# A change to a kernel

A Trainium2 kernel in raw Bass. Each change is traced through the code before it is run; then its result is given, and at the end why.

## The inputs

From the reference program:

~~~python
kernel_name = 'mk_lm_tower_d1_tok_ids1024_r4_de65ca'
~~~

The reference program's inputs, by name, type and shape:

~~~text
x: int32 [128, 128]
L0_tok_weight: float32 [32000, 256]
L0_attn_W_qkv: float32 [256, 768]
L0_attn_qn_w: float32 [256]
L0_attn_kn_w: float32 [256]
L0_attn_W_out: float32 [256, 256]
L0_attn_b_out: float32 [256]
L0_ffn_w_gate: int32 [768, 256]
L0_ffn_w_up: int32 [768, 256]
L0_ffn_w_down: int32 [256, 768]
~~~

## The kernel

This version passes the check below.

~~~python
from contextlib import ExitStack
import concourse.bass as bass
from concourse import mybir
ALU = mybir.AluOpType
ACT = mybir.ActivationFunctionType
F32 = mybir.dt.float32
F16 = mybir.dt.float16
BF16 = mybir.dt.bfloat16
I32 = mybir.dt.int32
U32 = mybir.dt.uint32
AX_X = mybir.AxisListType.X
P = 128
TILES = 2
BLOCK = 32
HEAD = 16
W_SCALE = 256.0
MAX_VAL = 448.0
MIN_POW = 2.0 ** -6
TO_ULP = 1.5 * 2.0 ** 20
EXPONENT = 0x7F800000
INT8 = 127.0
EPS_LN = 1e-5
EPS_RMS = 1e-6
EPS_DEN = 1e-6
class Group:
    def __init__(self, pair, offset):
        self.pair, self.offset = pair, offset
    def plus(self, n):
        return Group(self.pair, self.offset + n)
    @property
    def slot(self):
        return self.offset % 2
    def past(self, n):
        return not isinstance(self.pair, int) or self.offset >= n
    def count(self, per, done=0):
        return self.pair * (2 * per) + (self.offset * per + done)
    def slot_count(self, per, done=0):
        return self.pair * per + (self.offset // 2 * per + done)
def lm_tower(nc, tokens, table, w_qkv, qn_w, kn_w, norm_cols, w_out, b_out, w_gate, w_up, w_down, out):
    N, B = tokens.shape
    VOCAB, D = table.shape
    HID = w_gate.shape[1]
    NG = B // TILES
    C = D // P
    J = HID // P
    NB = TILES * D // BLOCK
    HC = P // HEAD
    TOK = TILES * P
    KVW = P + HC
    assert N == P and D == 256 and TILES == 2 and B % TILES == 0 and HID % P == 0
    ctx = ExitStack()
    with ctx:
        def sb(name, shape, dt):
            return ctx.enter_context(nc.sbuf_tensor(name, shape, dt))
        def ps(name, shape):
            return ctx.enter_context(nc.psum_tensor(name, shape, F32))
        def sem(name):
            return ctx.enter_context(nc.semaphore(name))
        idx_all = sb("idx_all", [P, B], I32)
        wqkv_f = sb("wqkv_f", [P, C, 3 * D], F32)
        wqkv_h = sb("wqkv_h", [P, C, 3 * D], F16)
        wqkv_l = sb("wqkv_l", [P, C, 3 * D], F16)
        wout_f = sb("wout_f", [P, C, D], F32)
        wout_h = sb("wout_h", [P, C, D], F16)
        wout_l = sb("wout_l", [P, C, D], F16)
        gate_i = sb("gate_i", [P, C, HID], I32)
        up_i = sb("up_i", [P, C, HID], I32)
        down_i = sb("down_i", [P, J, D], I32)
        gate_w = sb("gate_w", [P, C, HID], F16)
        up_w = sb("up_w", [P, C, HID], F16)
        down_w = sb("down_w", [P, J, D], F16)
        norm_row = sb("norm_row", [P, 2, D], F32)
        sign_row = sb("sign_row", [P, 2, D], F32)
        norm_col = sb("norm_col", [P, 2, C], F32)
        norm_abs = sb("norm_abs", [P, C], F32)
        norm_neg = sb("norm_neg", [P, C], F32)
        bias3 = sb("bias3", [3, D], F32)
        bias_hi = sb("bias_hi", [3, D], BF16)
        bias_mid = sb("bias_mid", [3, D], BF16)
        bias_lo = sb("bias_lo", [3, D], BF16)
        bias_r1 = sb("bias_r1", [3, D], F32)
        bias_r2 = sb("bias_r2", [3, D], F32)
        bias_s = sb("bias_s", [3, 3, D], F32)
        bias_parts = sb("bias_parts", [3, D], BF16)
        ones3 = sb("ones3", [3, P], BF16)
        ident = sb("ident", [P, P], F32)
        ones_col = sb("ones_col", [P, 1], F32)
        heads = sb("heads", [P, HC, HEAD], F32)
        kv_mask = sb("kv_mask", [P, C, P], F32)
        sum_mask = sb("sum_mask", [P, C, HC], F32)
        minus_half = sb("minus_half", [P, TILES], F32)
        plus_half = sb("plus_half", [P, TILES], F32)
        eps_ln = sb("eps_ln", [P, TILES], F32)
        eps_k = sb("eps_k", [P, TILES], F32)
        idx_now = sb("idx_now", [P, 2, TILES], I32)
        raw = sb("raw", [P, 2, TILES * D], F32)
        amax = sb("amax", [P, NB], F32)
        scale = sb("scale", [P, 2, NB], F32)
        inv_scale = sb("inv_scale", [P, NB], F32)
        xs = sb("xs", [P, TILES * D], F32)
        pow2 = sb("pow2", [P, TILES * D], F32)
        magic = sb("magic", [P, TILES * D], F32)
        shifted = sb("shifted", [P, TILES * D], F32)
        grid = sb("grid", [P, TILES * D], F32)
        h0 = sb("h0", [P, 2, TILES * D], F32)
        stats1 = sb("stats1", [P, TILES, 6], F32)
        mv1 = sb("mv1", [P, TILES, 2], F32)
        var1 = sb("var1", [P, TILES], F32)
        rstd1 = sb("rstd1", [P, TILES], F32)
        xn = sb("xn", [P, TILES * D], F32)
        x_h = sb("x_h", [P, C, TOK], F16)
        x_l = sb("x_l", [P, C, TOK], F16)
        sq_junk = sb("sq_junk", [P, TILES, D], F32)
        k_ssq = sb("k_ssq", [P, TILES], F32)
        k_var = sb("k_var", [P, TILES], F32)
        k_relu = sb("k_relu", [P, TILES, D], F32)
        v_aug = sb("v_aug", [P, TILES, C, P + 1], F32)
        q_relu = sb("q_relu", [P, C, TOK], F32)
        q_sq = sb("q_sq", [P, C, TOK], F32)
        q_var = sb("q_var", [P, TILES], F32)
        q_eps = sb("q_eps", [P, TILES], F32)
        kv = sb("kv", [P, TILES, C, KVW], F32)
        den = sb("den", [P, TILES, C, HC], F32)
        rec = sb("rec", [P, TILES, C, HC], F32)
        on = sb("on", [P, TILES, D], F32)
        o_h = sb("o_h", [P, C, TOK], F16)
        o_l = sb("o_l", [P, C, TOK], F16)
        h1 = sb("h1", [P, 2, TILES * D], F32)
        stats2 = sb("stats2", [P, TILES, 6], F32)
        mv2 = sb("mv2", [P, TILES, 2], F32)
        var2 = sb("var2", [P, TILES], F32)
        rstd2 = sb("rstd2", [P, TILES], F32)
        yn = sb("yn", [P, TILES * D], F32)
        y_h = sb("y_h", [P, C, TOK], F16)
        y_l = sb("y_l", [P, C, TOK], F16)
        sg = sb("sg", [P, 2, TOK], F32)
        hid = sb("hid", [P, 2, TOK], F32)
        hid_h = sb("hid_h", [P, J, TOK], F16)
        hid_l = sb("hid_l", [P, J, TOK], F16)
        result = sb("result", [P, 2, TILES * D], F32)
        ps_t = ps("ps_t", [P, C, TOK])
        ps_k = [ps(f"ps_k{t}", [P, 2 * D]) for t in range(TILES)]
        ps_q = ps("ps_q", [P, 2 * D])
        ps_s = ps("ps_s", [P, 2 * D])
        ps_g = [ps(f"ps_g{b}", [P, 2, TOK]) for b in range(2)]
        ps_d = ps("ps_d", [P, TILES, D])
        ps_kv = [ps_s, ps_k[0]]
        ps_o = [ps_s, ps_k[1]]
        small_landed = sem("small_landed")
        wqkv_landed = sem("wqkv_landed")
        wout_landed = sem("wout_landed")
        ffn_landed = sem("ffn_landed")
        idx_landed = sem("idx_landed")
        set_pool = sem("set_pool")
        set_dve = sem("set_dve")
        attn_ready = sem("attn_ready")
        ffn_w_ready = sem("ffn_w_ready")
        idx_staged = sem("idx_staged")
        rows_landed = [[sem(f"rows_landed_{s}{t}") for t in range(TILES)] for s in range(2)]
        amax_done = sem("amax_done")
        scale_done = sem("scale_done")
        inv_done = sem("inv_done")
        xs_done = sem("xs_done")
        pow2_done = sem("pow2_done")
        magic_done = sem("magic_done")
        shifted_done = sem("shifted_done")
        grid_done = sem("grid_done")
        h0_done = sem("h0_done")
        stats1_done = sem("stats1_done")
        mv1_done = sem("mv1_done")
        var1_done = sem("var1_done")
        rstd1_done = sem("rstd1_done")
        xn_done = sem("xn_done")
        xt_done = sem("xt_done")
        xh_done = sem("xh_done")
        xl_done = sem("xl_done")
        kvp_done = sem("kvp_done")
        q_done = sem("q_done")
        ssq_done = sem("ssq_done")
        kr_done = sem("kr_done")
        kvar_done = sem("kvar_done")
        beta_done = sem("beta_done")
        v_done = sem("v_done")
        qr_done = sem("qr_done")
        qsq_done = sem("qsq_done")
        qss_done = sem("qss_done")
        qvar_done = sem("qvar_done")
        qeps_done = sem("qeps_done")
        kvps_done = sem("kvps_done")
        kv_done = sem("kv_done")
        o_done = sem("o_done")
        den_done = sem("den_done")
        rec_done = sem("rec_done")
        on_done = sem("on_done")
        ot_done = sem("ot_done")
        oh_done = sem("oh_done")
        ol_done = sem("ol_done")
        proj_done = sem("proj_done")
        h1_done = sem("h1_done")
        stats2_done = sem("stats2_done")
        mv2_done = sem("mv2_done")
        var2_done = sem("var2_done")
        rstd2_done = sem("rstd2_done")
        yn_done = sem("yn_done")
        yt_done = sem("yt_done")
        yh_done = sem("yh_done")
        yl_done = sem("yl_done")
        gu_done = sem("gu_done")
        sg_done = sem("sg_done")
        hid_done = sem("hid_done")
        hh_done = sem("hh_done")
        hl_done = sem("hl_done")
        down_done = sem("down_done")
        res_done = sem("res_done")
        stored = [sem(f"stored_{s}") for s in range(2)]
        out_v = out.rearrange("(g t p) d -> g p t d", t=TILES, p=P)
        blocks = lambda ap: ap.rearrange("p (b e) -> p b e", e=BLOCK)
        def spread(ap):
            return ap.unsqueeze(2).to_broadcast([P, NB, BLOCK])
        FIRST_LOOP, LAST_LOOP = 3, NG - 4
        PAIRS = (LAST_LOOP - FIRST_LOOP + 1) // 2
        def run(eng, step):
            for g in range(-3, FIRST_LOOP):
                step(Group(0, g), True, g + 2 >= 0, g + 1 >= 0, g >= 0, g >= 1)
            with eng.Fori(0, PAIRS) as pair:
                for o in range(2):
                    step(Group(pair, FIRST_LOOP + o), True, True, True, True, True)
            for g in range(FIRST_LOOP + 2 * PAIRS, NG + 1):
                step(Group(0, g), g + 3 < NG, g + 2 < NG, g + 1 < NG, g < NG, True)
        block = ctx.enter_context(nc.Block())
        @block.sync
        def _(sp):
            sp.dma_start(idx_all[:, :], tokens).then_inc(idx_landed, 16)
            sp.dma_start(norm_row[:, 0, :], qn_w.partition_broadcast(P)).then_inc(small_landed, 16)
            sp.dma_start(norm_row[:, 1, :], kn_w.partition_broadcast(P)).then_inc(small_landed, 16)
            sp.dma_start(norm_col[:, :, :], norm_cols).then_inc(small_landed, 16)
            sp.dma_start(bias3[:, :], b_out.partition_broadcast(3)).then_inc(small_landed, 16)
            sp.dma_start(wqkv_f[:, :, :], w_qkv.rearrange("(c p) n -> p c n", p=P)).then_inc(wqkv_landed, 16)
            sp.dma_start(wout_f[:, :, :], w_out.rearrange("(c p) n -> p c n", p=P)).then_inc(wout_landed, 16)
            sp.dma_start(gate_i[:, :, :], w_gate.rearrange("(c p) n -> p c n", p=P)).then_inc(ffn_landed, 16)
            sp.dma_start(up_i[:, :, :], w_up.rearrange("(c p) n -> p c n", p=P)).then_inc(ffn_landed, 16)
            sp.dma_start(down_i[:, :, :], w_down.rearrange("(j p) n -> p j n", p=P)).then_inc(ffn_landed, 16)
            def step(g, load, quant, attn, ffn, tail):
                if tail:
                    f = g.plus(-1)
                    sp.wait_ge(res_done, f.count(1, 1))
                    row = f.count(1)
                    src = result[:, f.slot, :].rearrange("p (t d) -> p t d", t=TILES)
                    if isinstance(row, int):
                        dst = out_v[row]
                    else:
                        dst = out_v[bass.ds(row, 1)].rearrange("g p t d -> (g p) t d")
                    sp.dma_start(dst, src).then_inc(stored[f.slot], 16)
            run(sp, step)
            for s in range(2):
                sp.wait_ge(stored[s], 16 * (NG // 2))
        @block.gpsimd
        def _(pool):
            pool.memset(ident[:, :], 0.0).then_inc(set_pool, 1)
            pool.memset(heads[:, :, :], 1.0).then_inc(set_pool, 1)
            pool.memset(ones3[:, :], 1.0).then_inc(set_pool, 1)
            pool.memset(ones_col[:, :], 1.0).then_inc(set_pool, 1)
            pool.memset(minus_half[:, :], -0.5).then_inc(set_pool, 1)
            pool.memset(plus_half[:, :], 0.5).then_inc(set_pool, 1)
            pool.memset(eps_ln[:, :], EPS_LN).then_inc(set_pool, 1)
            pool.memset(eps_k[:, :], EPS_RMS * W_SCALE ** 2).then_inc(set_pool, 1)
            pool.wait_ge(set_pool, 8)
            pool.affine_select(out=ident[:, :], in_=ident[:, :], compare_op=ALU.not_equal, fill=1.0,
                               base=0, pattern=[[-1, P]], channel_multiplier=1).then_inc(set_pool, 1)
            pool.affine_select(out=heads[:, :, :], in_=heads[:, :, :], compare_op=ALU.is_ge, fill=0.0,
                               base=0, pattern=[[-HEAD, HC], [0, HEAD]], channel_multiplier=1).then_inc(set_pool, 1)
            pool.wait_ge(set_pool, 10)
            pool.affine_select(out=heads[:, :, :], in_=heads[:, :, :], compare_op=ALU.is_ge, fill=0.0,
                               base=HEAD - 1, pattern=[[HEAD, HC], [0, HEAD]], channel_multiplier=-1).then_inc(set_pool, 1)
            pool.wait_ge(idx_landed, 16)
            def step(g, load, quant, attn, ffn, tail):
                n, q, a, f = g.plus(3), g.plus(2), g.plus(1), g
                def low_part(j):
                    pool.wait_ge(hh_done, f.count(J, j + 1))
                    pool.tensor_tensor(hid_l[:, j, :], hid[:, j % 2, :], hid_h[:, j, :],
                                       ALU.subtract).then_inc(hl_done, 1)
                if load:
                    cols = n.count(TILES)
                    if isinstance(cols, int):
                        src = idx_all[:, cols:cols + TILES]
                    else:
                        src = idx_all[:, bass.ds(cols, TILES)]
                    for t in range(TILES):
                        if n.past(2):
                            pool.wait_ge(rows_landed[n.slot][t], n.slot_count(16))
                    pool.tensor_copy(idx_now[:, n.slot, :], src).then_inc(idx_staged, 1)
                if ffn:
                    pool.wait_ge(mv2_done, f.count(TILES, TILES))
                    pool.tensor_tensor(var2[:, :], mv2[:, :, 1], eps_ln[:, :], ALU.add).then_inc(var2_done, 1)
                    pool.wait_ge(var2_done, f.count(1, 1))
                    if f.past(1):
                        pool.wait_ge(yn_done, f.count(TILES))
                    pool.tensor_tensor(rstd2[:, :], var2[:, :], minus_half[:, :], ALU.pow).then_inc(rstd2_done, 1)
                if load:
                    pool.wait_ge(idx_staged, n.count(1, 1))
                    if n.past(2):
                        pool.wait_ge(xs_done, n.count(1, -1))
                if quant:
                    pool.wait_ge(inv_done, q.count(1, 1))
                    if q.past(1):
                        pool.wait_ge(pow2_done, q.count(1))
                        pool.wait_ge(shifted_done, q.count(1))
                    pool.tensor_tensor(blocks(xs[:, :]), blocks(raw[:, q.slot, :]), spread(inv_scale[:, :]),
                                       ALU.mult).then_inc(xs_done, 1)
                if attn:
                    pool.wait_ge(ssq_done, a.count(TILES, TILES))
                    pool.tensor_tensor(k_var[:, :], k_ssq[:, :], eps_k[:, :], ALU.add).then_inc(kvar_done, 1)
                    pool.wait_ge(kvar_done, a.count(1, 1))
                    if a.past(1):
                        pool.wait_ge(kvps_done, a.count(TILES))
                    pool.tensor_tensor(v_aug[:, :, :, P], k_var[:, :].unsqueeze(2).to_broadcast([P, TILES, C]),
                                       minus_half[:, 0:1].unsqueeze(2).to_broadcast([P, TILES, C]),
                                       ALU.pow).then_inc(beta_done, 1)
                if load:
                    for t in range(TILES):
                        pool.indirect_dma_start(
                            raw[:, n.slot, t * D:(t + 1) * D], None, table,
                            bass.IndirectOffsetOnAxis(ap=idx_now[:, n.slot, t:t + 1].bitcast(U32), axis=0),
                        ).then_inc(rows_landed[n.slot][t], 16)
                if quant:
                    pool.wait_ge(magic_done, q.count(1, 1))
                    pool.tensor_tensor(shifted[:, :], xs[:, :], magic[:, :], ALU.add).then_inc(shifted_done, 1)
                if ffn:
                    low_part(0)
                if attn:
                    pool.wait_ge(qvar_done, a.count(1, 1))
                    if a.past(1):
                        pool.wait_ge(den_done, a.count(TILES))
                    pool.tensor_tensor(q_eps[:, :], q_var[:, :], plus_half[:, :], ALU.pow).then_inc(qeps_done, 1)
                if quant:
                    pool.wait_ge(shifted_done, q.count(1, 1))
                    pool.tensor_tensor(grid[:, :], shifted[:, :], magic[:, :], ALU.subtract).then_inc(grid_done, 1)
                if ffn:
                    low_part(1)
                if quant:
                    pool.wait_ge(grid_done, q.count(1, 1))
                    if q.past(2):
                        pool.wait_ge(h1_done, q.count(1, -1))
                    pool.tensor_tensor(blocks(h0[:, q.slot, :]), blocks(grid[:, :]), spread(scale[:, q.slot, :]),
                                       ALU.mult).then_inc(h0_done, 1)
                if ffn:
                    low_part(2)
                    low_part(3)
                if quant:
                    pool.wait_ge(mv1_done, q.count(TILES, TILES))
                    pool.tensor_tensor(var1[:, :], mv1[:, :, 1], eps_ln[:, :], ALU.add).then_inc(var1_done, 1)
                    pool.wait_ge(var1_done, q.count(1, 1))
                    if q.past(1):
                        pool.wait_ge(xn_done, q.count(TILES))
                    pool.tensor_tensor(rstd1[:, :], var1[:, :], minus_half[:, :], ALU.pow).then_inc(rstd1_done, 1)
                if ffn:
                    low_part(4)
                    low_part(5)
            run(pool, step)
        @block.scalar
        def _(act):
            act.wait_ge(ffn_landed, 48)
            act.activation(gate_w[:, :, :], gate_i[:, :, :], ACT.Copy).then_inc(ffn_w_ready, 1)
            act.activation(up_w[:, :, :], up_i[:, :, :], ACT.Copy).then_inc(ffn_w_ready, 1)
            act.activation(down_w[:, :, :], down_i[:, :, :], ACT.Copy).then_inc(ffn_w_ready, 1)
            def step(g, load, quant, attn, ffn, tail):
                a, f = g.plus(1), g
                def k_square(t):
                    act.wait_ge(kvp_done, a.count(TILES, t + 1))
                    act.activation(sq_junk[:, t, :], ps_k[t][:, 0:D], ACT.Square, scale=D ** -0.5,
                                   accum_out=k_ssq[:, t:t + 1]).then_inc(ssq_done, 1)
                def k_relu_tile(t):
                    if a.past(1):
                        act.wait_ge(kvps_done, a.count(TILES, t + 1 - TILES))
                    act.activation(k_relu[:, t, :], ps_k[t][:, 0:D], ACT.Relu).then_inc(kr_done, 1)
                def v_tile(t):
                    act.wait_ge(beta_done, a.count(1, 1))
                    act.activation(v_aug[:, t, :, 0:P], ps_k[t][:, D:2 * D].rearrange("p (c e) -> p c e", c=C),
                                   ACT.Copy, scale=v_aug[:, t, 0, P:P + 1]).then_inc(v_done, 1)
                def hidden(j):
                    act.wait_ge(gu_done, f.count(J, j + 1))
                    if f.past(1) or j >= 2:
                        act.wait_ge(hid_done, f.count(J, j + 1 - 2))
                    act.activation(sg[:, j % 2, :], ps_g[j % 2][:, 0, :], ACT.Silu,
                                   scale=1.0 / INT8).then_inc(sg_done, 1)
                def high_part(j):
                    act.wait_ge(hid_done, f.count(J, j + 1))
                    if f.past(1):
                        act.wait_ge(down_done, f.count(J, j + 1 - J))
                    act.activation(hid_h[:, j, :], hid[:, j % 2, :], ACT.Copy).then_inc(hh_done, 1)
                if attn:
                    act.wait_ge(xt_done, a.count(1, 1))
                    if a.past(1):
                        act.wait_ge(q_done, a.count(1))
                    act.activation(x_h[:, :, :], ps_t[:, :, :], ACT.Copy).then_inc(xh_done, 1)
                    k_square(0)
                    k_relu_tile(0)
                    k_square(1)
                if ffn:
                    act.wait_ge(yt_done, f.count(1, 1))
                    if f.past(1):
                        act.wait_ge(gu_done, f.count(J))
                    act.activation(y_h[:, :, :], ps_t[:, :, :], ACT.Copy).then_inc(yh_done, 1)
                if attn:
                    k_relu_tile(1)
                    v_tile(0)
                    v_tile(1)
                    act.wait_ge(q_done, a.count(1, 1))
                    if a.past(1):
                        act.wait_ge(o_done, a.count(TILES))
                    act.activation(q_relu[:, :, :], ps_q[:, :].rearrange("p (c n) -> p c n", c=C),
                                   ACT.Relu).then_inc(qr_done, 1)
                if ffn:
                    hidden(0)
                if attn:
                    if a.past(1):
                        act.wait_ge(qss_done, a.count(1))
                    act.activation(q_sq[:, :, :], ps_q[:, :].rearrange("p (c n) -> p c n", c=C),
                                   ACT.Square).then_inc(qsq_done, 1)
                if ffn:
                    high_part(0)
                    hidden(1)
                    high_part(1)
                    hidden(2)
                    high_part(2)
                    hidden(3)
                if attn:
                    act.wait_ge(ot_done, a.count(1, 1))
                    if a.past(1):
                        act.wait_ge(proj_done, a.count(1))
                    act.activation(o_h[:, :, :], ps_t[:, :, :], ACT.Copy).then_inc(oh_done, 1)
                if ffn:
                    high_part(3)
                    hidden(4)
                    high_part(4)
                    hidden(5)
                    high_part(5)
            run(act, step)
        @block.vector
        def _(dve):
            done = [0]
            def chain(ins):
                done[0] += 1
                ins.then_inc(set_dve, 1)
                dve.wait_ge(set_dve, done[0])
            dve.wait_ge(small_landed, 64)
            chain(dve.tensor_scalar(sign_row[:, :, :], norm_row[:, :, :], 0.0, 2.0 * W_SCALE, ALU.is_ge, ALU.mult))
            chain(dve.tensor_scalar(sign_row[:, :, :], sign_row[:, :, :], -W_SCALE, None, ALU.add))
            chain(dve.tensor_tensor(norm_abs[:, :], norm_col[:, 0, :], norm_col[:, 1, :], ALU.mult))
            chain(dve.tensor_scalar(norm_neg[:, :], norm_abs[:, :], -1.0, None, ALU.mult))
            chain(dve.tensor_tensor(norm_abs[:, :], norm_abs[:, :], norm_neg[:, :], ALU.max))
            dve.wait_ge(wqkv_landed, 16)
            for c in range(C):
                chain(dve.tensor_tensor(wqkv_f[:, c, 0:2 * D], wqkv_f[:, c, 0:2 * D],
                                        sign_row[:, :, :].rearrange("p a d -> p (a d)"), ALU.mult))
                chain(dve.tensor_scalar(wqkv_f[:, c, 2 * D:3 * D], wqkv_f[:, c, 2 * D:3 * D], W_SCALE, None, ALU.mult))
            chain(dve.tensor_copy(wqkv_h[:, :, :], wqkv_f[:, :, :]))
            chain(dve.tensor_tensor(wqkv_l[:, :, :], wqkv_f[:, :, :], wqkv_h[:, :, :], ALU.subtract))
            dve.wait_ge(wout_landed, 16)
            chain(dve.tensor_scalar(wout_f[:, :, :], wout_f[:, :, :], W_SCALE, None, ALU.mult))
            chain(dve.tensor_copy(wout_h[:, :, :], wout_f[:, :, :]))
            chain(dve.tensor_tensor(wout_l[:, :, :], wout_f[:, :, :], wout_h[:, :, :], ALU.subtract))
            dve.wait_ge(set_pool, 11)
            for c in range(C):
                chain(dve.tensor_scalar(kv_mask[:, c, :], heads[:, :, :].rearrange("p h e -> p (h e)"),
                                        norm_abs[:, c:c + 1], None, ALU.mult))
                chain(dve.tensor_scalar(sum_mask[:, c, :], heads[:, :, 0], norm_abs[:, c:c + 1], None, ALU.mult))
            chain(dve.tensor_scalar(bias3[:, :], bias3[:, :], W_SCALE ** 2, None, ALU.mult))
            chain(dve.tensor_copy(bias_hi[:, :], bias3[:, :]))
            chain(dve.tensor_tensor(bias_r1[:, :], bias3[:, :], bias_hi[:, :], ALU.subtract))
            chain(dve.tensor_copy(bias_mid[:, :], bias_r1[:, :]))
            chain(dve.tensor_tensor(bias_r2[:, :], bias_r1[:, :], bias_mid[:, :], ALU.subtract))
            chain(dve.tensor_copy(bias_lo[:, :], bias_r2[:, :]))
            chain(dve.tensor_scalar(bias_s[:, 0, :], bias_hi[:, :], ident[0:3, 0:1], None, ALU.mult))
            chain(dve.scalar_tensor_tensor(bias_s[:, 1, :], bias_mid[:, :], ident[0:3, 1:2], bias_s[:, 0, :],
                                           ALU.mult, ALU.add))
            dve.scalar_tensor_tensor(bias_parts[:, :], bias_lo[:, :], ident[0:3, 2:3], bias_s[:, 1, :],
                                     ALU.mult, ALU.add).then_inc(attn_ready, 1)
            def step(g, load, quant, attn, ffn, tail):
                n, q, a, f, b = g.plus(3), g.plus(2), g.plus(1), g, g.plus(-1)
                def hidden(j):
                    dve.wait_ge(sg_done, f.count(J, j + 1))
                    if f.past(1) or j >= 2:
                        dve.wait_ge(hl_done, f.count(J, j + 1 - 2))
                    dve.scalar_tensor_tensor(hid[:, j % 2, :], ps_g[j % 2][:, 1, :], 0.5 / INT8, sg[:, j % 2, :],
                                             ALU.mult, ALU.mult).then_inc(hid_done, 1)
                def kv_out(t):
                    dve.wait_ge(kvps_done, a.count(TILES, t + 1))
                    if a.past(1):
                        dve.wait_ge(o_done, a.count(TILES, t + 1 - TILES))
                    src = ps_kv[t][:, 0:C * (P + 1)].rearrange("p (c e) -> p c e", c=C)
                    dve.tensor_tensor(kv[:, t, :, 0:P], src[:, :, 0:P], kv_mask[:, :, :], ALU.mult).then_inc(kv_done, 1)
                    dve.tensor_tensor(kv[:, t, :, P:KVW], src[:, :, P:P + 1].to_broadcast([P, C, HC]),
                                      sum_mask[:, :, :], ALU.mult).then_inc(kv_done, 1)
                def normalise(t):
                    dve.wait_ge(o_done, a.count(TILES, t + 1))
                    dve.wait_ge(qeps_done, a.count(1, 1))
                    src = ps_o[t][:, 0:C * KVW].rearrange("p (c e) -> p c e", c=C)
                    dve.tensor_scalar(den[:, t, :, :], src[:, :, P:KVW], q_eps[:, t:t + 1], None,
                                      ALU.add).then_inc(den_done, 1)
                    dve.wait_ge(den_done, a.count(TILES, t + 1))
                    dve.reciprocal(rec[:, t, :, :], den[:, t, :, :]).then_inc(rec_done, 1)
                    dve.wait_ge(rec_done, a.count(TILES, t + 1))
                    if a.past(1):
                        dve.wait_ge(ot_done, a.count(1))
                    dve.tensor_tensor(on[:, t, :].rearrange("p (c h e) -> p c h e", c=C, h=HC),
                                      src[:, :, 0:P].rearrange("p c (h e) -> p c h e", h=HC),
                                      rec[:, t, :, :].unsqueeze(3).to_broadcast([P, C, HC, HEAD]),
                                      ALU.mult).then_inc(on_done, 1)
                if ffn:
                    dve.wait_ge(proj_done, f.count(1, 1))
                    dve.scalar_tensor_tensor(h1[:, f.slot, :], ps_q[:, :], W_SCALE ** -2, h0[:, f.slot, :],
                                             ALU.mult, ALU.add).then_inc(h1_done, 1)
                if attn:
                    dve.wait_ge(xh_done, a.count(1, 1))
                    dve.tensor_tensor(x_l[:, :, :], ps_t[:, :, :], x_h[:, :, :], ALU.subtract).then_inc(xl_done, 1)
                if ffn:
                    dve.wait_ge(h1_done, f.count(1, 1))
                    for t in range(TILES):
                        dve.bn_stats(stats2[:, t, :], h1[:, f.slot, t * D:(t + 1) * D]).then_inc(stats2_done, 1)
                    if f.past(1):
                        dve.wait_ge(var2_done, f.count(1))
                    dve.wait_ge(stats2_done, f.count(TILES, TILES))
                if quant:
                    dve.wait_ge(scale_done, q.count(1, 1))
                    if q.past(1):
                        dve.wait_ge(xs_done, q.count(1))
                    dve.reciprocal(inv_scale[:, :], scale[:, q.slot, :]).then_inc(inv_done, 1)
                if ffn:
                    for t in range(TILES):
                        dve.bn_aggr(mv2[:, t, :], stats2[:, t, :]).then_inc(mv2_done, 1)
                if tail:
                    dve.wait_ge(down_done, b.count(J, J))
                    if b.past(2):
                        dve.wait_ge(stored[b.slot], b.slot_count(16))
                    dve.scalar_tensor_tensor(result[:, b.slot, :], ps_d[:, :, :].rearrange("p t d -> p (t d)"),
                                             2.0 / INT8, h1[:, b.slot, :], ALU.mult, ALU.add).then_inc(res_done, 1)
                if ffn:
                    dve.wait_ge(rstd2_done, f.count(1, 1))
                    for t in range(TILES):
                        dve.tensor_scalar(yn[:, t * D:(t + 1) * D], h1[:, f.slot, t * D:(t + 1) * D],
                                          mv2[:, t, 0:1], rstd2[:, t:t + 1], ALU.subtract,
                                          ALU.mult).then_inc(yn_done, 1)
                if quant:
                    dve.wait_ge(xs_done, q.count(1, 1))
                    dve.tensor_scalar(pow2[:, :].bitcast(I32), xs[:, :].bitcast(I32), EXPONENT, None,
                                      ALU.bitwise_and).then_inc(pow2_done, 1)
                    dve.wait_ge(pow2_done, q.count(1, 1))
                    if q.past(1):
                        dve.wait_ge(grid_done, q.count(1))
                    dve.tensor_scalar(magic[:, :], pow2[:, :], MIN_POW, TO_ULP, ALU.max, ALU.mult).then_inc(magic_done, 1)
                if ffn:
                    dve.wait_ge(yh_done, f.count(1, 1))
                    dve.tensor_tensor(y_l[:, :, :], ps_t[:, :, :], y_h[:, :, :], ALU.subtract).then_inc(yl_done, 1)
                    hidden(0)
                if attn:
                    kv_out(0)
                    kv_out(1)
                if ffn:
                    hidden(1)
                if attn:
                    dve.wait_ge(qss_done, a.count(1, 1))
                    dve.tensor_scalar(q_var[:, :], ps_q[:, 0:TILES], EPS_DEN ** 2 / D,
                                      EPS_DEN ** 2 * EPS_RMS * W_SCALE ** 2, ALU.mult, ALU.add).then_inc(qvar_done, 1)
                    normalise(0)
                    normalise(1)
                if ffn:
                    hidden(2)
                if load:
                    for t in range(TILES):
                        dve.wait_ge(rows_landed[n.slot][t], n.slot_count(16, 16))
                    dve.tensor_reduce(amax[:, :], blocks(raw[:, n.slot, :]), AX_X, ALU.max,
                                      apply_absolute_value=True).then_inc(amax_done, 1)
                if ffn:
                    hidden(3)
                if attn:
                    dve.wait_ge(oh_done, a.count(1, 1))
                    dve.tensor_tensor(o_l[:, :, :], ps_t[:, :, :], o_h[:, :, :], ALU.subtract).then_inc(ol_done, 1)
                if quant:
                    dve.wait_ge(h0_done, q.count(1, 1))
                    for t in range(TILES):
                        dve.bn_stats(stats1[:, t, :], h0[:, q.slot, t * D:(t + 1) * D]).then_inc(stats1_done, 1)
                    dve.wait_ge(stats1_done, q.count(TILES, TILES))
                if load:
                    dve.wait_ge(amax_done, n.count(1, 1))
                    if n.past(2):
                        dve.wait_ge(h0_done, n.count(1, -1))
                    dve.tensor_scalar(scale[:, n.slot, :], amax[:, :], 1.0 / MAX_VAL, 2.0 ** -126, ALU.mult,
                                      ALU.max).then_inc(scale_done, 1)
                if quant:
                    for t in range(TILES):
                        dve.bn_aggr(mv1[:, t, :], stats1[:, t, :]).then_inc(mv1_done, 1)
                if ffn:
                    hidden(4)
                    hidden(5)
                if quant:
                    dve.wait_ge(rstd1_done, q.count(1, 1))
                    if q.past(1):
                        dve.wait_ge(xt_done, q.count(1))
                    for t in range(TILES):
                        dve.tensor_scalar(xn[:, t * D:(t + 1) * D], h0[:, q.slot, t * D:(t + 1) * D],
                                          mv1[:, t, 0:1], rstd1[:, t:t + 1], ALU.subtract,
                                          ALU.mult).then_inc(xn_done, 1)
            run(dve, step)
        @block.tensor
        def _(pe):
            pe.wait_ge(attn_ready, 1)
            pe.wait_ge(set_pool, 11)
            pe.wait_ge(ffn_w_ready, 3)
            def transposes(src):
                for c in range(C):
                    for t in range(TILES):
                        last = pe.transpose(ps_t[:, c, t * P:(t + 1) * P],
                                            src[:, t * D + c * P:t * D + (c + 1) * P], ident[:, :])
                return last
            def split_product(dst, lhs, rhs):
                n = 0
                for c in range(C):
                    for x, w in ((0, 0), (0, 1), (1, 0)):
                        last = pe.matmul(dst, lhs[x](c), rhs[w](c), start=(n == 0), stop=(n == 3 * C - 1))
                        n += 1
                return last
            def step(g, load, quant, attn, ffn, tail):
                a, f, b = g.plus(1), g, g.plus(-1)
                def project_kv(t):
                    if t == 0:
                        if a.past(1):
                            pe.wait_ge(kv_done, a.count(2 * TILES))
                    else:
                        if a.past(1):
                            pe.wait_ge(on_done, a.count(TILES))
                    x = [lambda c, s=s: s[:, c, t * P:(t + 1) * P] for s in (x_h, x_l)]
                    w = [lambda c, s=s: s[:, c, D:3 * D] for s in (wqkv_h, wqkv_l)]
                    split_product(ps_k[t][:, :], x, w).then_inc(kvp_done, 1)
                def down(fg, j):
                    pe.wait_ge(hl_done, fg.count(J, j + 1))
                    if j == 0:
                        if fg.past(1):
                            pe.wait_ge(res_done, fg.count(1))
                    for t in range(TILES):
                        for n, part in enumerate((hid_h, hid_l)):
                            last = pe.matmul(ps_d[:, t, :], part[:, j, t * P:(t + 1) * P], down_w[:, j, :],
                                             start=(j == 0 and t == 0 and n == 0),
                                             stop=(j == J - 1 and t == TILES - 1 and n == 1), skip_group_check=True)
                    last.then_inc(down_done, 1)
                def gate_up(j):
                    if f.past(1) or j >= 2:
                        pe.wait_ge(hid_done, f.count(J, j + 1 - 2))
                    for m, w in enumerate((gate_w, up_w)):
                        n = 0
                        for c in range(C):
                            for part in (y_h, y_l):
                                last = pe.matmul(ps_g[j % 2][:, m, :], w[:, c, j * P:(j + 1) * P], part[:, c, :],
                                                 start=(n == 0), stop=(n == 2 * C - 1))
                                n += 1
                    last.then_inc(gu_done, 1)
                def kv_product(t):
                    pe.wait_ge(v_done, a.count(TILES, t + 1))
                    for c in range(C):
                        last = pe.matmul(ps_kv[t][:, c * (P + 1):(c + 1) * (P + 1)],
                                         k_relu[:, t, c * P:(c + 1) * P], v_aug[:, t, c, :], start=True, stop=True)
                    last.then_inc(kvps_done, 1)
                def attend(t):
                    pe.wait_ge(kv_done, a.count(2 * TILES, 2 * t + 2))
                    for c in range(C):
                        last = pe.matmul(ps_o[t][:, c * KVW:(c + 1) * KVW], q_relu[:, c, t * P:(t + 1) * P],
                                         kv[:, t, c, :], start=True, stop=True)
                    last.then_inc(o_done, 1)
                if attn:
                    pe.wait_ge(xn_done, a.count(TILES, TILES))
                    if a.past(1):
                        pe.wait_ge(ol_done, a.count(1))
                    transposes(xn).then_inc(xt_done, 1)
                if tail:
                    down(b, 3)
                    down(b, 4)
                    down(b, 5)
                if attn:
                    pe.wait_ge(xl_done, a.count(1, 1))
                    project_kv(0)
                    project_kv(1)
                if ffn:
                    pe.wait_ge(yn_done, f.count(TILES, TILES))
                    if not attn:
                        pe.wait_ge(ol_done, f.count(1, 1))
                    transposes(yn).then_inc(yt_done, 1)
                if attn:
                    if a.past(1):
                        pe.wait_ge(h1_done, a.count(1))
                    for m in range(C):
                        w = [lambda c, s=s: s[:, c, m * P:(m + 1) * P] for s in (wqkv_h, wqkv_l)]
                        x = [lambda c, s=s: s[:, c, :] for s in (x_h, x_l)]
                        last = split_product(ps_q[:, m * TOK:(m + 1) * TOK], w, x)
                    last.then_inc(q_done, 1)
                if ffn:
                    pe.wait_ge(yl_done, f.count(1, 1))
                    gate_up(0)
                if attn:
                    if a.past(1):
                        pe.wait_ge(on_done, a.count(TILES, 1 - TILES))
                    kv_product(0)
                    kv_product(1)
                if ffn:
                    gate_up(1)
                if attn:
                    pe.wait_ge(qsq_done, a.count(1, 1))
                    for t in range(TILES):
                        for c in range(C):
                            last = pe.matmul(ps_q[:, t:t + 1], q_sq[:, c, t * P:(t + 1) * P], ones_col[:, :],
                                             start=(c == 0), stop=(c == C - 1))
                    last.then_inc(qss_done, 1)
                    attend(0)
                    attend(1)
                if ffn:
                    gate_up(2)
                    down(f, 0)
                    gate_up(3)
                if attn:
                    pe.wait_ge(on_done, a.count(TILES, TILES))
                    if ffn:
                        pe.wait_ge(yl_done, f.count(1, 1))
                    transposes(on[:, :, :].rearrange("p t d -> p (t d)")).then_inc(ot_done, 1)
                if ffn:
                    down(f, 1)
                    gate_up(4)
                    gate_up(5)
                    down(f, 2)
                if attn:
                    pe.wait_ge(ol_done, a.count(1, 1))
                    pe.wait_ge(qvar_done, a.count(1, 1))
                    for t in range(TILES):
                        pe.matmul(ps_q[:, t * D:(t + 1) * D], ones3[:, :], bias_parts[:, :], start=True, stop=False)
                        n = 0
                        for c in range(C):
                            for o, w in ((o_h, wout_h), (o_h, wout_l), (o_l, wout_h)):
                                last = pe.matmul(ps_q[:, t * D:(t + 1) * D], o[:, c, t * P:(t + 1) * P], w[:, c, :],
                                                 start=False, stop=(n == 3 * C - 1))
                                n += 1
                    last.then_inc(proj_done, 1)
            run(pe, step)
def kernel(**inputs):
    import numpy as np
    import concourse.bacc as bacc
    from concourse import mybir as mb
    from concourse.bass_utils import run_bass_kernel_spmd
    nc = bacc.Bacc("TRN2", target_bir_lowering=False, num_devices=1)
    laid_out = {
        "tokens": np.asarray(inputs["x"]).T,
        "table": np.asarray(inputs["L0_tok_weight"]),
        "w_qkv": np.asarray(inputs["L0_attn_W_qkv"]),
        "qn_w": np.asarray(inputs["L0_attn_qn_w"]),
        "kn_w": np.asarray(inputs["L0_attn_kn_w"]),
        "norm_cols": np.stack([np.asarray(inputs["L0_attn_qn_w"]), np.asarray(inputs["L0_attn_kn_w"])])
        .reshape(2, -1, 128).transpose(2, 0, 1),
        "w_out": np.asarray(inputs["L0_attn_W_out"]),
        "b_out": np.asarray(inputs["L0_attn_b_out"]),
        "w_gate": np.asarray(inputs["L0_ffn_w_gate"]).T,
        "w_up": np.asarray(inputs["L0_ffn_w_up"]).T,
        "w_down": np.asarray(inputs["L0_ffn_w_down"]).T,
    }
    arrays, args = {}, []
    for name, a in laid_out.items():
        a = np.ascontiguousarray(a)
        arrays[name] = a
        args.append(nc.dram_tensor(name, a.shape, mb.dt.from_np(a.dtype), kind="ExternalInput").ap())
    n, b = laid_out["tokens"].shape
    d = laid_out["table"].shape[1]
    args.append(nc.dram_tensor("out", (b * n, d), mb.dt.float32, kind="ExternalOutput").ap())
    lm_tower(nc, *args)
    r = run_bass_kernel_spmd(nc, [arrays], core_ids=[0])
    return r.results[0]["out"].reshape(b, n, d)
~~~

## The check

Each version is built for the chip and then run in the instruction-level simulator with its race detector on. The run must end, and the outputs must be finite and agree with the reference within bounds. A version can fail by a data race, a semaphore race, a deadlock, NaN or inf, wrong values, a read of memory that it has not written, or a refusal by the build. The simulator fills memory that was never written with NaN and refuses most reads of bytes that still belong to an earlier tile.

## Change 1, to the kernel above

~~~diff
--- before.py
+++ after.py
@@ -335,8 +335,6 @@
                 if quant:
                     pool.wait_ge(shifted_done, q.count(1, 1))
                     pool.tensor_tensor(grid[:, :], shifted[:, :], magic[:, :], ALU.subtract).then_inc(grid_done, 1)
-                if ffn:
-                    low_part(1)
                 if quant:
                     pool.wait_ge(grid_done, q.count(1, 1))
                     if q.past(2):
@@ -344,8 +342,8 @@
                     pool.tensor_tensor(blocks(h0[:, q.slot, :]), blocks(grid[:, :]), spread(scale[:, q.slot, :]),
                                        ALU.mult).then_inc(h0_done, 1)
                 if ffn:
+                    low_part(1)
                     low_part(2)
-                    low_part(3)
                 if quant:
                     pool.wait_ge(mv1_done, q.count(TILES, TILES))
                     pool.tensor_tensor(var1[:, :], mv1[:, :, 1], eps_ln[:, :], ALU.add).then_inc(var1_done, 1)
@@ -354,6 +352,7 @@
                         pool.wait_ge(xn_done, q.count(TILES))
                     pool.tensor_tensor(rstd1[:, :], var1[:, :], minus_half[:, :], ALU.pow).then_inc(rstd1_done, 1)
                 if ffn:
+                    low_part(3)
                     low_part(4)
                     low_part(5)
             run(pool, step)
@@ -566,41 +565,41 @@
                     normalise(1)
                 if ffn:
                     hidden(2)
+                if quant:
+                    dve.wait_ge(h0_done, q.count(1, 1))
+                    for t in range(TILES):
+                        dve.bn_stats(stats1[:, t, :], h0[:, q.slot, t * D:(t + 1) * D]).then_inc(stats1_done, 1)
+                    dve.wait_ge(stats1_done, q.count(TILES, TILES))
+                if ffn:
+                    hidden(3)
+                if quant:
+                    for t in range(TILES):
+                        dve.bn_aggr(mv1[:, t, :], stats1[:, t, :]).then_inc(mv1_done, 1)
+                if attn:
+                    dve.wait_ge(oh_done, a.count(1, 1))
+                    dve.tensor_tensor(o_l[:, :, :], ps_t[:, :, :], o_h[:, :, :], ALU.subtract).then_inc(ol_done, 1)
+                if ffn:
+                    hidden(4)
+                if quant:
+                    dve.wait_ge(rstd1_done, q.count(1, 1))
+                    if q.past(1):
+                        dve.wait_ge(xt_done, q.count(1))
+                    for t in range(TILES):
+                        dve.tensor_scalar(xn[:, t * D:(t + 1) * D], h0[:, q.slot, t * D:(t + 1) * D],
+                                          mv1[:, t, 0:1], rstd1[:, t:t + 1], ALU.subtract,
+                                          ALU.mult).then_inc(xn_done, 1)
+                if ffn:
+                    hidden(5)
                 if load:
                     for t in range(TILES):
                         dve.wait_ge(rows_landed[n.slot][t], n.slot_count(16, 16))
                     dve.tensor_reduce(amax[:, :], blocks(raw[:, n.slot, :]), AX_X, ALU.max,
                                       apply_absolute_value=True).then_inc(amax_done, 1)
-                if ffn:
-                    hidden(3)
-                if attn:
-                    dve.wait_ge(oh_done, a.count(1, 1))
-                    dve.tensor_tensor(o_l[:, :, :], ps_t[:, :, :], o_h[:, :, :], ALU.subtract).then_inc(ol_done, 1)
-                if quant:
-                    dve.wait_ge(h0_done, q.count(1, 1))
-                    for t in range(TILES):
-                        dve.bn_stats(stats1[:, t, :], h0[:, q.slot, t * D:(t + 1) * D]).then_inc(stats1_done, 1)
-                    dve.wait_ge(stats1_done, q.count(TILES, TILES))
-                if load:
                     dve.wait_ge(amax_done, n.count(1, 1))
                     if n.past(2):
                         dve.wait_ge(h0_done, n.count(1, -1))
                     dve.tensor_scalar(scale[:, n.slot, :], amax[:, :], 1.0 / MAX_VAL, 2.0 ** -126, ALU.mult,
                                       ALU.max).then_inc(scale_done, 1)
-                if quant:
-                    for t in range(TILES):
-                        dve.bn_aggr(mv1[:, t, :], stats1[:, t, :]).then_inc(mv1_done, 1)
-                if ffn:
-                    hidden(4)
-                    hidden(5)
-                if quant:
-                    dve.wait_ge(rstd1_done, q.count(1, 1))
-                    if q.past(1):
-                        dve.wait_ge(xt_done, q.count(1))
-                    for t in range(TILES):
-                        dve.tensor_scalar(xn[:, t * D:(t + 1) * D], h0[:, q.slot, t * D:(t + 1) * D],
-                                          mv1[:, t, 0:1], rstd1[:, t:t + 1], ALU.subtract,
-                                          ALU.mult).then_inc(xn_done, 1)
             run(dve, step)
         @block.tensor
         def _(pe):
@@ -672,9 +671,9 @@
                         pe.wait_ge(ol_done, a.count(1))
                     transposes(xn).then_inc(xt_done, 1)
                 if tail:
+                    down(b, 2)
                     down(b, 3)
                     down(b, 4)
-                    down(b, 5)
                 if attn:
                     pe.wait_ge(xl_done, a.count(1, 1))
                     project_kv(0)
@@ -684,6 +683,8 @@
                     if not attn:
                         pe.wait_ge(ol_done, f.count(1, 1))
                     transposes(yn).then_inc(yt_done, 1)
+                if tail:
+                    down(b, 5)
                 if attn:
                     if a.past(1):
                         pe.wait_ge(h1_done, a.count(1))
@@ -724,7 +725,6 @@
                     down(f, 1)
                     gate_up(4)
                     gate_up(5)
-                    down(f, 2)
                 if attn:
                     pe.wait_ge(ol_done, a.count(1, 1))
                     pe.wait_ge(qvar_done, a.count(1, 1))
~~~

### Trace

1. Hunks in order.
 - Pool: `low_part(1)` moves from before the `h0` multiply to after it; `low_part(3)` moves from before `var1`/`rstd1` to after. Touches `hid_l`, `hl_done`.
 - DVE: after `hidden(2)` the order becomes `stats1`, `hidden(3)`, `mv1`, `o_l`, `hidden(4)`, `xn`, `hidden(5)`, `amax`, `scale`. Touches `stats1`, `mv1`, `xn`, `amax`, `scale`, `ps_t`, `hid`.
 - PE tail: before `project_kv`, `down(b, 3..5)` becomes `down(b, 2..4)`.
 - PE: `down(b, 5)` now follows `transposes(yn)`.
 - PE: `down(f, 2)` is dropped from the step that produced it.

2. Pool against DVE, g=0 (f=0, a=1, q=2). Does `hidden(3)` starve? It waits `hl_done` ≥ 2, met by `low_part(1)`, which follows `h0`. `h0` needs `grid_done` ≥ 3 and `h1_done` ≥ 1; DVE issues `h1` for group 0 at the top of the step. `low_part(1)` needs `hh_done` ≥ 2, from ACT after `hid_done` ≥ 2. Then `low_part(2)` needs `hid_done` 3, and `hidden(2)` precedes the wait on `h0_done`. No cycle here.

3. Next, `mv1_done` ≥ 6 for Pool: `bn_aggr` follows `hidden(3)`, whose `sg_done` ≥ 4 comes from ACT after `gate_up(3)`. That needs `hid_done` ≥ 2 and `down(f, 0)` (`hl_done` ≥ 1). Satisfied. `low_part(3)` needs `hh_done` 4, behind ACT's `o_h`, itself behind `transposes(on)`; PE reaches that after `on_done`, already issued by `normalise`. `hidden(4)` needs `hl_done` ≥ 3 (`low_part(2)`), and `xn` needs `rstd1_done` ≥ 3, ahead of `low_part(3)` on Pool. `hidden(5)` needs `hl_done` ≥ 4. The chain runs through.

4. Statistics hazards. `bn_aggr` still comes after `dve.wait_ge(stats1_done, q.count(TILES, TILES))`. Is `mv1` overwritten while Pool reads it? The preceding group's `rstd1_done` wait sits before the next `bn_aggr`, and `rstd1` follows `var1_done`. Pool's next `rstd1` still waits `xn_done`.

5. Load part last on DVE. `scale` slot n%2 is rewritten after `h0_done` ≥ n-1, so group n-2 has finished with it. The reader `inv_scale` is in the next step behind `scale_done`; `raw` is reused only after Pool has waited `inv_done`, hence after `amax` and `scale`. Ordered.

6. Deferred `down(f, 2)`. Could ACT overwrite `hid_h[2]` first? `high_part(2)` waits `down_done` ≥ 6(f-1)+3, which is exactly the deferred `down(b, 2)`. `low_part(2)` follows `hh_done`, so `hid_l[2]` inherits that order. PE issues j as 0,1 | 2,3,4,5, so the counter remains in j order.

7. Moved `down(b, 5)`. Who needs it? DVE's tail: `dve.wait_ge(down_done, b.count(J, J))`, then the `result` instruction. At g=1, b=0 and J=6 (the code uses j 0..5), so the wait is for 6. After step g=0 PE has done `down` 0 and 1: `down_done` = 2. In step g=1 it does 2, 3, 4: `down_done` = 5. The sixth is `down(b, 5)`.

8. What stands before `down(b, 5)` on PE at g=1? `pe.wait_ge(yn_done, f.count(TILES, TILES))` with f=1: `yn_done` ≥ 4, then `transposes(yn)`. Step g=0 gave `yn_done` = 2. The other two increments come from the `yn` instructions of f=1. On DVE those follow the tail block: `mv2`, then `if tail:` wait `down_done` ≥ 6 and `result`, then `if ffn:` wait `rstd2_done` and `yn`. No diff hunk touches that section.

9. Could another engine break it? `down_done` is incremented only in PE's `down`, `yn_done` only in DVE's `yn`. DVE stands at `down_done` ≥ 6 with 5 reached, PE stands at `yn_done` ≥ 4 with 2 reached. Each engine executes its own stream in program order, and the Trainium skill's PSUM page makes DVE's queue strict FIFO; PE's reordering only pulls weight loads ahead and does not pass a semaphore wait. The cycle is closed, independent of timing. In the old order all three tail `down` calls preceded the `yn` transposes, so 6 was reached.

10. Is g=1 reached? Steps -3 to 0 have `tail` false, so neither the wait nor the late `down` exists; steps 2 to 5 above found them running. PE at g=1 passes `xl_done` because `x_l` precedes the tail on DVE, and `project_kv(1)` has `on_done` from the preceding step. It then sits at `yn_done`.

11. Weighing: no race, operand or space fault was found in the earlier steps; buffers and shapes are unchanged. The circular wait between DVE's `result` and PE's `transposes(yn)` is certain at g=1, before any store. The forecast is a hang.

Verdict before the run: it deadlocks (chance of passing: 2 in 100).

### Result

The version deadlocked.

~~~text
DeadlockException: Deadlock detected!
simulate(): machine quiescent with 46 timeline(s) still parked — deadlock:
  core 0 I-1378: parked on SemWait { wait: SyncWait { sync_type: semaphore, id: 167, ant_name: Some("down_done"), wait_mode: sem_ge_imm, wait_value: Some(6), wait_reg: None }, receive_overhead_ns: 7 }
  core 0 I-2228: parked on SemWait { wait: SyncWait { sync_type: semaphore, id: 158, ant_name: Some("yn_done"), wait_mode: sem_ge_imm, wait_value: Some(4), wait_reg: None }, receive_overhead_ns: 29 }
[cut]
~~~

## Trying a fix

Steps 7 to 9 already found this. The parked wait for `down_done` 6 is DVE's, before `result` at g=1; the one for `yn_done` 4 is PE's, before `transposes(yn)`. The rest is cut. `down(b, 5)` must precede PE's wait; after `project_kv(1)` it stays deferred.

~~~diff
--- before.py
+++ after.py
@@ -679,4 +679,6 @@
                     project_kv(0)
                     project_kv(1)
+                if tail:
+                    down(b, 5)
                 if ffn:
                     pe.wait_ge(yn_done, f.count(TILES, TILES))
@@ -684,6 +686,4 @@
                         pe.wait_ge(ol_done, f.count(1, 1))
                     transposes(yn).then_inc(yt_done, 1)
-                if tail:
-                    down(b, 5)
                 if attn:
                     if a.past(1):
~~~

At g=1 `down(b, 5)` now needs only `hl_done` 6 from the preceding step, and `project_kv` needs `x_l`, issued before DVE's tail, and earlier groups' counts. `down_done` reaches 6, so `result` and `yn` can follow. The order of j stays 2, 3, 4, 5, and no buffer changes. The remaining risk is a fault in the reordered statistics, `xn` or load work that first shows after g=1; the recounted waits there are ordered. Chance of passing: 92 in 100.

The patched version passed the check.

The pass confirms that the circular wait is gone and that the rest of the change runs through in the simulator; the patched version was not run on a chip. The patch cures the fault. It gives up only the place of `down(b, 5)` behind `transposes(yn)`; it still follows `project_kv(1)`. To keep that place, DVE's `result` block could be moved behind `yn` instead. No hunk was tested alone.

## Why change 1 failed

The deciding rule comes from the code: each engine reaches its waits in program order, and each of the two waits needs an increment behind the other. Before the change the same DVE order was safe, because `down(b, 5)` preceded PE's wait for `yn`. A chip would hang too (not run). The Trainium skill's page on debugging hangs lists an unsatisfiable set of semaphore waits as a cause.

The trace in hindsight. The forecast was right, for the real cause. Steps 7 to 9 decided it and hold on a recount. One clause of step 9, that PE's reordering "does not pass a semaphore wait", is not needed for the finding, since matmuls stay in program order. The result confirms the cycle of step 9 and fits g=1 in step 10. It does not test the race claims of steps 4 to 6 beyond the point where the engines stopped; the patched version's pass supports them in the simulator, since its repair moves only `down(b, 5)`.

To carry over. When an instruction that increments a semaphore is moved behind another wait on its engine, check whether what that other wait needs comes, directly or through further engines, only after a wait that counts the moved increment; run this for the first trip in which both waits exist.
